# Bidirectional row recurrence, projection, normalization and a masked top-channel bottleneck with residual

A Trainium2 kernel in raw Bass, and a series of changes to it. Each change is traced through the code, then its result is given.

A recurrence walks the 96 rows in two directions: TensorE forms the gates in PSUM, ScalarE applies the gate functions and VectorE prepares the states. `projection` multiplies the rows by `wp` into `y` and measures them, and `residual` folds the norms, applies ReLU and ranks hidden channels per image, keeping 144. `gather` uses one-hot matmuls to pack the weights of the chosen channels into `wt`: 128 channels per image, and the last 16 of all eight images as a ninth unit, `ROW_B`. `bottleneck` takes the image in 12 chunks of 8 rows: `pw1`, a depthwise stage on TensorE or VectorE, `pw2` into `ps2` (the last group into `ps1`), then a masked product that an accumulating DMA adds to the output. Each phase gives each engine it uses its own instruction stream, and counted semaphores order the streams.

## The inputs

The reference program's inputs, by name, type and shape:

~~~text
x: float32 [8, 48, 96, 96]
L0_conv_w_f: float32 [192, 96, 3, 3]
L0_conv_b_f: float32 [192]
L0_conv_w_b: float32 [192, 96, 3, 3]
L0_conv_b_b: float32 [192]
L0_conv_w_proj: float32 [48, 96]
L0_conv_gamma: float32 [48]
L0_conv_beta: float32 [48]
L1_conv_w_pw1: float32 [288, 48]
L1_conv_bn1_g: float32 [288]
L1_conv_bn1_b: float32 [288]
L1_conv_bn1_m: float32 [288]
L1_conv_bn1_v: float32 [288]
L1_conv_w_dw: float32 [288, 1, 3, 3]
L1_conv_bnd_g: float32 [288]
L1_conv_bnd_b: float32 [288]
L1_conv_bnd_m: float32 [288]
L1_conv_bnd_v: float32 [288]
L1_conv_w_pw2: float32 [48, 288]
L1_conv_bn2_g: float32 [48]
L1_conv_bn2_b: float32 [48]
L1_conv_bn2_m: float32 [48]
L1_conv_bn2_v: float32 [48]
L1_conv_w_mask: float32 [1, 48]
L1_conv_b_mask: float32 [1]
L1_conv_w_sal: float32 [288, 48]
L1_conv_b_sal: float32 [288]
~~~

## The kernel

This version passes the check below. Parts that the changes do not touch are left out, as marked.

~~~python
from contextlib import ExitStack
import numpy as np
import concourse.bass as bass
from concourse import mybir
F32 = mybir.dt.float32
F32R = mybir.dt.float32r
I32 = mybir.dt.int32
BF16 = mybir.dt.bfloat16
ACT = mybir.ActivationFunctionType
ALU = mybir.AluOpType
AX = mybir.AxisListType
B, C, H, W = 8, 48, 96, 96
HB = B // 2
HC = 48
HID = 288
P = 128
LO, HI = 0, 64
PX = H * W
NH = HB * W
WP = W + 2
HG = 96
NG = HID // HG
TOPK = 144
EPS = 1e-5
S1, T1, TAP, SD, TD, W2, NPAR = 0, 1, 2, 11, 12, 13, 64
UNITS = 3
UC = 64
CH = 8
CPX = CH * W
NCH = H // CH
X1_PART = 16 * W
X_PARTS = HB * PX // X1_PART
KEPT = 3
KEPT_PX = 2 * B * W
CONSTS = 3 * P + HG + 2 * UNITS * UC
ROW_B = B
P_IMAGES = (0, 4, 1, 5, 2, 6)
D_UNITS = (ROW_B, 3, 7)
D_IMAGES = D_UNITS[1:]
GROUPS = (0, 1, 3, 2)
W_A = 0
W_B = W_A + HB * P
W_DG = W_B + HB * 32
W_P2 = W_DG + len(P_IMAGES) * 9 * 32
FOLDED = 2 + 64
W_D2 = W_P2 + len(P_IMAGES) * 2 * FOLDED
W_B2 = W_D2 + len(D_IMAGES) * 64
W_PRM = W_B2 + 8 * C + 16
W_PRB = W_PRM + 13 * (B + 1)
W_ZT = W_PRB + 4
WCOLS = W_ZT + 1
H1_PX = (CH + 2) * WP
SHARED = max(2 * KEPT * KEPT_PX, WCOLS + 5 * H1_PX + CPX)
def carved(shared, at, *shape):
    size = 1
    for n in shape:
        size *= n
# ... lines 58 to 63 left out
def at_least(eng, sem, value):
    if not isinstance(value, int) or value > 0:
        eng.wait_ge(sem, value)
def recurrence(nc, x_steps, w_gates, w_kinds, h_rows, x_lanes, x_parts, x_copied, h_kept, w_proj, wp, wp_loaded):
    STEPS = H
    SETS = 8
    FULL = B * WP
    XC = 16
    XR = C - XC
    KEEP = 40.0
    with ExitStack() as ctx:
        def sb(name, shape, dt=F32):
            return ctx.enter_context(nc.sbuf_tensor(name, shape, dt))
        def sem(name):
            return ctx.enter_context(nc.semaphore(name))
# ... lines 79 to 94 left out
        gates = [[ctx.enter_context(nc.psum_tensor(f"gates{p}{d}", [P, 2, 512], F32)) for d in range(2)] for p in range(2)]
# ... lines 96 to 112 left out
        def halves(p):
            return slice(HB * p, HB * p + HB)
        def lanes(d):
            return slice(HI * d, HI * d + HC)
        block = ctx.enter_context(nc.Block())
        def turns(eng, body):
            body(0, True, False)
            with eng.Fori(1, STEPS // 2 - 1) as i:
                body(i, False, False)
            body(STEPS // 2 - 1, False, True)
        def load_weights(eng, d):
            def src(row, lanes_by, count, tap, taps):
                a = w_gates[row:row + 1, 1 + tap, 2 * d:2 * d + 2, :]
                return bass.AP(tensor=a.tensor, offset=a.offset, ap=[[lanes_by * 28 * P, count]] + taps + [[1, 2 * P]])
# ... lines 127 to 131 left out
            for n in range(2):
                eng.dma_start(w_raw[base + n:base + 32:2, 3:6], src(even, 2, 16, 0, each)).then_inc(w_loaded[d], 16)
                eng.dma_start(w_raw[base + 32 + n:base + 64:2, 3:6], src(last, 1, 16, 0, each)).then_inc(w_loaded[d], 16)
            both = [[4 * P, 2]]
            eng.dma_start(w_raw[base:base + 32, 6], src(even, 2, 16, 0, both)).then_inc(w_loaded[d], 16)
            eng.dma_start(w_raw[base + 32:base + 64, 6], src(last, 1, 16, 0, both)).then_inc(w_loaded[d], 16)
            eng.dma_start(w_raw[base:base + 16, 7], src(even, 2, 16, 2, [])).then_inc(w_loaded[d], 16)
            eng.dma_start(w_raw[base + 16:base + 32, 7], src(last, 1, 16, 2, [])).then_inc(w_loaded[d], 16)
            eng.dma_start(w_raw[base + 32:base + 34, 7], w_gates[96:98, 0, 2 * d:2 * d + 2, :]).then_inc(w_loaded[d], 16)
        @block.sync
        def _(sp):
            def load_raw(t, e):
                for d in range(2):
                    a = x_steps[t, HI * d + XC:HI * d + C]
                    twice = bass.AP(tensor=a.tensor, offset=a.offset, ap=[[B * W, XR], [0, 2], [1, B * W]])
                    sp.dma_start(x_raw[e][HI * d:HI * d + HI].rearrange("p b w -> p (b w)"), twice).then_inc(raw_in[e], 16)
            def load_next(t, e):
                for d in range(2):
                    sp.dma_start(sig_o[e][HI * d + HC:HI * d + HI], x_steps[t, HI * d:HI * d + XC]).then_inc(next_in[e], 16)
            def shift(e):
                high = [x_both[e][HI * d:HI * d + HI:2].bitcast(F32).rearrange("p b w -> p (b w)") for d in range(2)]
                for d, a in enumerate(high):
                    own = x_taps[e][HI * d:HI * d + HI].bitcast(F32).rearrange("p b w -> p (b w)")[:, 0:FULL - 2]
                    two = bass.AP(tensor=a.tensor, offset=a.offset, ap=[a.ap[0], [1, 2], [1, FULL - 2]])
                    sp.dma_start(own, two).then_inc(taps_in[e], 16)
                for d, a in enumerate(high):
                    own = x_last[e][HI * d:HI * d + XR].bitcast(F32).rearrange("p b w -> p (b w)")
                    sp.dma_start(own, a).then_inc(last_in[e], 16)
            def store_h(i, e):
                for d in range(2):
# ... lines 162 to 166 left out
                    else:
                        to = h_rows[two, own, row]
                    sp.dma_start(to, h_new[e][own]).then_inc(h_stored[e], 16)
            load_raw(0, 0)
            sp.wait_ge(dve_clear, 1)
            a = w_kinds[0:1, 1, 0:1]
            ones = bass.AP(tensor=a.tensor, offset=a.offset, ap=[[4, HI], [1, 1]])
            sp.dma_start(minus[1:P:2], ones, allow_slow_non_contiguous=True).then_inc(minus_loaded, 16)
            for d in range(2):
                sp.dma_start(h_new[1][HI * d + HC:HI * d + HI], x_steps[0, HI * d:HI * d + XC]).then_inc(first_in, 16)
# ... lines 177 to 179 left out
            for e in range(2):
# ... lines 181 to 185 left out
                load_raw(2 + e, e)
            def body(i, first=False, raw=True, last=False):
                for e in range(2):
                    t = 2 * i + e
# ... lines 190 to 214 left out
        def _(pe):
            pe.wait_ge(w_high_ready, 2)
            pe.wait_ge(ones_ready, 2)
            def product(p, d, m, w, n, moving, start=False, stop=False):
                own = slice(HI * d, HI * d + HI)
                return nc.tensor.matmul(gates[p][d][:, m, 0:NH], w[own, n, m, :], moving[own], start=start, stop=stop)
# ... lines 221 to 270 left out
            def gate(out, p, d, m, col, func):
                at = slice(HI * d, HI * d + HC)
                return nc.scalar.activation(out[at], gates[p][d][col:col + HC, m, 0:NH].rearrange("p (b w) -> p b w", b=HB), func)
# ... lines 274 to 302 left out
            def cast_x(u, e, loaded):
                dve.wait_ge(raw_in[e], loaded)
                nc.vector.tensor_copy(x_both[e][:, :, 1:1 + W], x_raw[e][:]).then_inc(x_cast, 1)
            def finish_x(u, e):
                dve.wait_ge(x_cast, u + 1)
                nc.vector.scalar_tensor_tensor(x_both[e][:, :, 1:1 + W], x_both[e][:, :, 1:1 + W].bitcast(F32), minus[:, 0:1],
                                               x_raw[e][:], ALU.mult, ALU.add).then_inc(x_ready, 1)
            def split(q, e, p):
                b = halves(p)
                nc.vector.tensor_copy(state[1 - e][:, 0, b, 1:1 + W], h_new[e][:, b]).then_inc(hi_ready, 1)
                dve.wait_ge(hi_ready, q + 3)
                nc.vector.tensor_tensor(state[1 - e][:, 1, b, 1:1 + W], h_new[e][:, b],
                                        state[1 - e][:, 0, b, 1:1 + W].bitcast(F32), ALU.subtract).then_inc(lo_ready, 1)
# ... lines 316 to 400 left out
def projection(nc, h_rows, h_kept, wp, wp_loaded, y, stats):
    ROWS, BUFS = 2, 4
    TURN = ROWS * BUFS
    TURNS = H // TURN
    HERE = 2 * KEPT
    SHORT = -(-HERE // BUFS)
    with ExitStack() as ctx:
        def sem(name):
            return ctx.enter_context(nc.semaphore(name))
        h_in = [ctx.enter_context(nc.sbuf_tensor(f"h_in{n}", [P, ROWS, B, W], F32)) for n in range(BUFS)]
        ps = ctx.enter_context(nc.psum_tensor("proj", [P, TURN, 512], F32))
# ... lines 412 to 414 left out
        def pair_at(i, n):
            if isinstance(i, int) and BUFS * i + n < HERE:
                place = BUFS * i + n
                return place if place < KEPT else place - HERE + H // 2
            return i * BUFS + (n - KEPT)
        def row_at(i, k):
            return pair_at(i, k // ROWS) * ROWS + k % ROWS
        def loads_before(i, n):
            return i - sum(1 for j in range(SHORT) if BUFS * j + n < HERE)
        def turns(eng, body):
            for i in range(SHORT + 1):
                body(i)
            with eng.Fori(SHORT + 1, TURNS) as i:
                body(i)
        @block.sync
        def _(sp):
            def body(i):
                for n in range(BUFS):
                    if isinstance(i, int) and BUFS * i + n < HERE:
                        continue
                    if not isinstance(i, int) or loads_before(i, n):
                        sp.wait_ge(row_summed, TURN * (i - 1) + ROWS * (n + 1))
                    sp.dma_start(h_in[n][:], h_rows[pair_at(i, n)]).then_inc(h_loaded[n], 16)
            turns(sp, body)
        @block.tensor
        def _(pe):
            pe.wait_ge(wp_loaded, 16)
            def body(i):
                for k in range(TURN):
# ... lines 444 to 451 left out
                    for half in range(2):
                        mm = nc.tensor.matmul(ps[64 * half:64 * half + 64, k, 0:NH], wp[:],
                                              h[:, k % ROWS, HB * half:HB * half + HB, :],
                                              start=True, stop=True)
                    mm.then_inc(row_summed, 1)
            turns(pe, body)
        @block.scalar
        def _(act):
            def body(i):
                for k in range(TURN):
                    act.wait_ge(row_summed, TURN * i + k + 1)
                    nc.scalar.activation(y[:, :, bass.ds(row_at(i, k), 1), :],
                                         ps[:, k, 0:NH].rearrange("p (b r w) -> p b r w", b=HB, r=1),
                                         ACT.Identity).then_inc(row_kept, 1)
            turns(act, body)
        @block.vector
        def _(dve):
            def body(i):
                for k in range(TURN):
                    dve.wait_ge(row_kept, TURN * i + k + 1)
                    nc.vector.bn_stats(stats[:, bass.ds(row_at(i, k) * 6, 6)],
                                       y[:, :, bass.ds(row_at(i, k), 1), :]).then_inc(row_measured, 1)
            turns(dve, body)
            dve.wait_ge(row_measured, H)
def residual(nc, shared, y, stats, consts, norms, x_parts, x_copied, sums, folded, prefetch, w_mask, b_mask, mask_rows, masks_stored,
             cst, ws, bs, par, loaded, place, passes, ident32, half_of):
    PART = X1_PART
    PARTS = X_PARTS
    BUFS = 6
    BLOCK = 512
    BLOCKS = PX // BLOCK
    with ExitStack() as ctx:
        def sb(name, shape, dt=F32):
            return ctx.enter_context(nc.sbuf_tensor(name, shape, dt))
        def sem(name):
            return ctx.enter_context(nc.semaphore(name))
# ... lines 488 to 499 left out
        logits = ctx.enter_context(nc.psum_tensor("logits", [P, 2, BLOCK], F32))
# ... lines 501 to 514 left out
        ps_s = ctx.enter_context(nc.psum_tensor("ps_s", [P, NG, B], F32))
        ps_b = [ctx.enter_context(nc.psum_tensor(f"ps_b{n}", [P, 512], F32)) for n in range(2)]
        ps_p = ctx.enter_context(nc.psum_tensor("ps_p", [P, NG, B], F32))
        ps_z = ctx.enter_context(nc.psum_tensor("ps_z", [P, C], F32))
        ps_t = ctx.enter_context(nc.psum_tensor("ps_t", [P, B], F32))
# ... lines 520 to 526 left out
        def load(sp, i):
            sp.dma_start(x_in[i % BUFS][:], x_parts[i]).then_inc(x_loaded[i % BUFS], 16)
        def own(i):
            return y[:, i % HB].rearrange("p r w -> p (r w)")[:, i // HB * PART:(i // HB + 1) * PART]
        @block.sync
        def _(sp):
# ... lines 533 to 538 left out
            for half in range(2):
                lanes = slice(64 * half, 64 * half + 64)
                sp.dma_start(w_one[lanes, 31:32], w_mask[lanes, 64 * half:64 * half + 1],
                             allow_slow_non_contiguous=True).then_inc(mask_loaded, 16)
            sp.dma_start(limit[:, 0:1], b_mask).then_inc(mask_loaded, 16)
            for i in range(2, PARTS):
# ... lines 545 to 553 left out
        def _(dve):
            count = [0]
            def then(ins):
                count[0] += 1
                ins.then_inc(step, 1)
                dve.wait_ge(step, count[0])
# ... lines 560 to 568 left out
            nc.vector.tensor_scalar(ratio[:, 0:1], half_stat[:, 0:1], half_stat[:, 0:1], -1.0, ALU.mult,
                                    ALU.mult).then_inc(side_step, 1)
            dve.wait_ge(side_step, 2)
            then(nc.vector.tensor_tensor(nv[:, 0, 7:8], ratio[:, 0:1], half_stat[:, 1:2], ALU.add))
# ... lines 573 to 579 left out
            then(nc.vector.tensor_tensor(folded[:, 0, :], ratio[:], nv[:, 1, :], ALU.mult))
            nc.vector.tensor_tensor(tmp[:], folded[:, 0, :], nv[:, 3, :], ALU.mult).then_inc(side_step, 1)
            dve.wait_ge(side_step, 3)
            then(nc.vector.tensor_tensor(folded[:, 1, :], nv[:, 2, :], tmp[:], ALU.subtract))
            dve.wait_ge(mask_loaded, 48)
            nc.vector.tensor_scalar(limit[:, 1:2], limit[:, 0:1], -1.0, None, ALU.mult).then_inc(limit_ready, 1)
            for i in range(PARTS):
                dve.wait_ge(relued, i + 1)
# ... lines 588 to 591 left out
            dve.wait_ge(added, PARTS)
            nc.vector.tensor_reduce(sums[:], part_sums[:].rearrange("p (n b) -> p b n", b=HB), AX.X, ALU.add).then_inc(sums_ready, 1)
            def do(ins, wait=True):
                d[0] += 1
                ins.then_inc(dve_did, 1)
                if wait:
                    dve.wait_ge(dve_did, d[0])
            dve.wait_ge(loaded, 80)
            nc.vector.tensor_scalar(scales[:], ident[0:C, 0:C], folded[0:C, 0, 6:7], None, ALU.mult).then_inc(scales_ready, 1)
            for g in range(NG):
                do(nc.vector.tensor_copy(par[:, g, S1:T1 + 1], folded[0:HG, :, g]), False)
# ... lines 603 to 610 left out
                                               ALU.is_gt, ALU.add, accum_out=above[:, g, b:b + 1]), False)
                marks["counted", b] = d[0]
            dve.wait_ge(dve_did, d[0])
            do(nc.vector.tensor_scalar(chosen[:], above[:], float(TOPK), None, ALU.is_lt))
            marks["chosen"] = d[0]
            dve.wait_ge(limit_ready, 1)
            dve.wait_ge(logits_done, 1)
            nc.vector.tensor_scalar(masks, logits[:], limit[:, 1:2], None, ALU.is_ge).then_inc(masks_ready, 1)
            nc.vector.tensor_reduce(ident32[:], ident.rearrange("p (k c) -> p c k", k=4), AX.X, ALU.add)
            nc.vector.tensor_reduce(half_of[:], ident.rearrange("p (a g k) -> p g a k", a=2, g=4), AX.XY, ALU.add)
            dve.wait_ge(pe_did, marks_pe("places", 0))
            do(nc.vector.scalar_tensor_tensor(place[:], ps_p[0:HG], 1.0, chosen[:], ALU.add, ALU.mult))
            do(nc.vector.tensor_scalar(place[:], place[:], -1.0, None, ALU.add))
            do(nc.vector.tensor_reduce(most[:], ps_t[0:HG], AX.X, ALU.max))
            dve.wait_ge(scales_spread, 1)
            for g in range(NG):
                nc.vector.tensor_tensor(par[:, g, W2:W2 + C], par[:, g, W2:W2 + C], ps_z[0:HG], ALU.mult).then_inc(w2_scaled, 1)
            dve.wait_ge(w2_scaled, NG)
            do(nc.vector.tensor_scalar(passes[0:1, 0:1], most[0:1], float(TOPK), 1.0, ALU.is_gt, ALU.add))
        @block.scalar
        def _(act):
# ... lines 632 to 634 left out
            for i in range(PARTS):
                at = own(i)
                nc.scalar.activation(at, at, ACT.Relu, bias=folded[:, 1, 7:8],
                                     scale=folded[:, 0, 7:8]).then_inc(relued, 1)
            act.wait_ge(pe_did, 1)
            for g in range(NG):
                nc.scalar.activation(sal[:, g, :], ps_s[0:HG, g, :], ACT.Sigmoid, bias=bs[:, g:g + 1],
                                     scale=1.0 / PX).then_inc(act_did, 1)
            act.wait_ge(act_did, NG)
            for b in range(B):
# ... lines 645 to 650 left out
        def _(pe):
            pe.wait_ge(pairing_loaded, 16)
            pe.wait_ge(step, 3)
            nc.tensor.matmul(ps, pairing[:], moments[:], start=True, stop=True).then_inc(averaged, 1)
            pe.wait_ge(mask_loaded, 48)
            def block_of(j, pairs):
# ... lines 657 to 662 left out
                if j == BLOCKS - 1 and pairs[-1] == HB - 1:
                    mm.then_inc(logits_done, 1)
            for j in range(BLOCKS - 3):
                if j % 3 == 0:
# ... lines 667 to 669 left out
            for j in range(BLOCKS - 3, BLOCKS):
                block_of(j, (0, 1))
            def did(mm, name):
                mm.then_inc(pe_did, 1)
                t[0] += 1
                assert t[0] == marks_pe(*name), name
# ... lines 676 to 683 left out
            pe.wait_ge(scales_ready, 1)
            nc.tensor.matmul(ps_z[0:HG, :], ones[0:C, 0:HG], scales[:], start=True, stop=True).then_inc(scales_spread, 1)
            for b in range(B):
                pe.wait_ge(spread_ready, b + 1)
# ... lines 688 to 704 left out
        def _(pool):
            nc.gpsimd.memset(w_one[:], 0.0).then_inc(one_clear, 1)
def marks_pe(what, n):
    if what == "sal":
        return 1
    if what == "spread":
        return 2 + n
    if what == "places":
        return 2 + B
def gather(nc, shared, cst, par, w1, place, folded, packs, packs_stored, passes, ident32, half_of):
    ORDER = [pair + HB * half for pair in range(HB) for half in range(2)]
    FOLD = C + 2
    with ExitStack() as ctx:
        def sb(name, shape, dt=F32):
            return ctx.enter_context(nc.sbuf_tensor(name, shape, dt))
        def sem(name):
            return ctx.enter_context(nc.semaphore(name))
# ... lines 722 to 725 left out
        ps_w = [ctx.enter_context(nc.psum_tensor(f"ps_w{n}", [P, 512], F32)) for n in range(2)]
        ps_q = [ctx.enter_context(nc.psum_tensor(f"ps_q{n}", [P, 512], F32)) for n in range(2)]
        ps_tail = ctx.enter_context(nc.psum_tensor("ps_tail", [P, 512], F32))
# ... lines 729 to 733 left out
        ODD = len(P_IMAGES) // 2
        def odd_before(n):
            return min(max(n, 0) // 2, ODD)
        def tile(q):
            return spare if q else wt
        def repeated(ap, count):
            return bass.AP(tensor=ap.tensor, offset=ap.offset, ap=[ap.ap[0], [0, count]] + list(ap.ap[1:]))
# ... lines 741 to 752 left out
        def _(pool):
            def program(q):
                nc.gpsimd.memset(tile(q)[:, W_B:W_B + HB * 32], 0.0)
                nc.gpsimd.memset(tile(q)[:, W_P2:W_PRM], 0.0).then_inc(cleared, 1)
            program(0)
            n = pool.value_load(passes[0:1, 0:1], min_val=1, max_val=2)
            with pool.If(n > 1):
                program(1)
        @block.tensor
        def _(pe):
            def program(q):
                for k, b in enumerate(ORDER):
                    pair, half = b % HB, b // HB
                    if half == 0:
                        pe.wait_ge(onehot_ready, (B + 1) * q + k + 2)
                        at_least(pe, w1_copied, HB * q + pair - 1)
                        for g in range(NG):
                            for h in range(2):
                                mm = nc.tensor.matmul(ps_w[pair % 2][64 * h:64 * h + 64, 0:TOPK], w1[:, g, :],
                                                      onehot[:, g, pair + HB * h, :], start=(g == 0), stop=(g == NG - 1),
                                                      skip_group_check=True)
                        mm.then_inc(w1_gathered, 1)
                    at_least(pe, params_ready, B * q + k - 1)
                    at_least(pe, copied_out, (B - ODD) * q + max(k - 1, 0) - odd_before(k - 1))
                    at_least(pe, folds_copied, ODD * q + odd_before(k - 1))
                    for g in range(NG):
                        for m in range(2):
                            mm = nc.tensor.matmul(ps_q[k % 2][64 * m:64 * m + 64, 0:NPAR], onehot[:, g, b, 64 * m:64 * m + 64],
                                                  par[:, g, :], start=(g == 0), stop=(g == NG - 1), skip_group_check=True)
                    mm.then_inc(gathered, 1)
                at_least(pe, last_copied, q)
                pe.wait_ge(onehot_ready, (B + 1) * (q + 1))
                for turn in range(2):
                    for g in range(NG):
                        for i in range(HB):
                            lane = 32 * ((i + 2 * turn) % HB)
                            mm = nc.tensor.matmul(ps_tail[lane:lane + 32, NPAR * turn:NPAR * (turn + 1)],
                                                  onehot_b[:, g, i, :, :], par[:, g, :],
                                                  start=(g == 0), stop=(g == NG - 1), skip_group_check=True)
                mm.then_inc(tail_gathered, 1)
            n = pe.value_load(passes[0:1, 0:1], min_val=1, max_val=2)
            program(0)
# ... lines 795 to 797 left out
        def _(act):
            def program(q):
                act.wait_ge(cleared, q + 1)
                for pair in range(HB):
# ... lines 802 to 804 left out
                    for half in range(2):
                        own, to = slice(64 * half, 64 * half + 64), W_B + 32 * pair + 16 * half
                        last = nc.scalar.activation(tile(q)[own, to:to + 16], got[own, P:TOPK], ACT.Copy)
                    last.then_inc(w1_copied, 1)
                    if pair < ODD:
                        k = 2 * pair + 1
# ... lines 811 to 823 left out
        def _(dve):
            def program(q):
# ... lines 826 to 841 left out
                for k, b in enumerate(ORDER):
                    dve.wait_ge(gathered, B * q + k + 1)
                    got = ps_q[k % 2]
                    nc.vector.tensor_copy(w[:, W_PRM + 13 * b:W_PRM + 13 * b + 13], got[:, 0:W2]).then_inc(params_ready, 1)
                    if b in P_IMAGES:
                        u = P_IMAGES.index(b)
# ... lines 848 to 858 left out
                        to = W_DG + 32 * 9 * u
                        nc.vector.tensor_tensor(w[:, to:to + 32 * 9].rearrange("p (t k) -> p t k", t=9),
                                                repeated(ident32[:], 9), taps, ALU.mult).then_inc(diagonal, 1)
                    else:
                        u = D_IMAGES.index(b)
                        nc.vector.tensor_copy(w[:, W_D2 + 64 * u:W_D2 + 64 * u + C], got[:, W2:W2 + C]).then_inc(copied_out, 1)
                dve.wait_ge(tail_gathered, q + 1)
                nc.vector.tensor_copy(w[:, W_PRM + 13 * B:W_PRM + 13 * B + 13], ps_tail[:, 0:W2])
                for turn in range(2):
                    for g in range(4):
                        to = W_B2 + C * (4 * turn + g)
                        nc.vector.tensor_scalar(w[:, to:to + C], ps_tail[:, NPAR * turn + W2:NPAR * turn + W2 + C],
                                                half_of[:, g:g + 1], None, ALU.mult)
                for x in range(2):
                    for h in range(2):
                        own = slice(64 * h, 64 * h + 64)
                        turn = x ^ h
                        nc.vector.tensor_copy(w[own, W_PRB + 2 * x:W_PRB + 2 * x + 2],
                                              ps_tail[own, NPAR * turn + SD:NPAR * turn + TD + 1])
                if q == 0:
                    nc.vector.tensor_copy(w[:, W_ZT:W_ZT + 1], folded[:, 1, 6:7]).then_inc(last_copied, 1)
                else:
# ... lines 881 to 885 left out
def bottleneck(nc, shared, y, out_lanes, packs, passes, mask_rows, masks_stored):
    NP, ND, NZ = len(P_IMAGES) // 2, len(D_UNITS), len(GROUPS)
    JOBS = 9
    with ExitStack() as ctx:
        def sb(name, shape, dt=F32):
            return ctx.enter_context(nc.sbuf_tensor(name, shape, dt))
        def sem(name):
            return ctx.enter_context(nc.semaphore(name))
# ... lines 894 to 903 left out
        ps1 = ctx.enter_context(nc.psum_tensor("ps1", [P, 2, 512], F32))
        psd = ctx.enter_context(nc.psum_tensor("psd", [P, 4, 512], F32))
        ps2 = ctx.enter_context(nc.psum_tensor("ps2", [P, 2, 512], F32))
# ... lines 907 to 914 left out
        pw2_done, zm_done = sem("pw2_done"), sem("zm_done")
        def par(unit, col):
            return wt[:, W_PRM + 13 * unit + col:W_PRM + 13 * unit + col + 1]
        def rows(ap):
            return ap.rearrange("p (m r w) -> p m r w", m=2, w=W)
        def window(h1, tap):
            dy, dx = divmod(tap, 3)
            return h1[:, dy:dy + CH, dx:dx + W].rearrange("p (m r) w -> p m r w", m=2)
        def span(c, r):
            first, last = CH * c - 1 + 5 * r, CH * c + 4 + 5 * r
            lo, hi = max(first, 0), min(last, H)
            return lo, hi, 5 * r + lo - first
        FIRST_PAIR, SECOND_PAIR, DVE_PAIR, THIRD_PAIR = 0, 1, 3, 2
        AT = {SECOND_PAIR: 0, DVE_PAIR: 2, THIRD_PAIR: 4, FIRST_PAIR: 6}
        def job(c, slot, r=0):
            return 3 + JOBS * (c - 1 if slot == FIRST_PAIR else c) + AT[slot] + r if c or slot != FIRST_PAIR else r
        def job_b(c):
            return 2 + JOBS * c
        def group(c, g):
            return NZ * c + g
        ALL_JOBS = JOBS * NCH
        LATE = group(NCH - 1, NZ - 2)
        LAST = group(NCH - 1, NZ - 1)
        def bank_of(j, n):
            return (ps1[:, n], psd[:, n], psd[:, 2 + n])[j if j < 3 else 0]
        def sums_of(n):
            return ps1 if n == LAST else ps2
        ALL_D, ALL_P, ALL_Z = ND * NCH, NP * NCH, NZ * NCH
        def pair_of(b, c):
            return NP * c + P_IMAGES.index(b) // 2
        def h1_of(b, c):
            if b in P_IMAGES:
                return h1p[P_IMAGES.index(b) % 2 + 2 * (pair_of(b, c) % 2)]
            return h1d[(ND * c + D_UNITS.index(b)) % 2]
        def over_passes(eng, one_pass):
            one_pass(0)
            n = eng.value_load(passes[0:1, 0:1], min_val=1, max_val=2)
            with eng.If(n > 1):
                one_pass(1)
        block = ctx.enter_context(nc.Block())
        @block.sync
        def _(sp):
# ... lines 957 to 975 left out
            with sp.If(npass > 1):
                sp.wait_ge(out_added, 16 * (ALL_Z - 1))
                sp.wait_ge(late_added, 16)
                sp.dma_start(wt[:], packs).then_inc(w_in, 16)
                masks(1)
                sp.wait_ge(w_in, 32)
        @block.tensor
        def _(pe):
            def one_pass(o):
                J, D, PU, Z = ALL_JOBS * o, ALL_D * o, ALL_P * o, ALL_Z * o
                def begin(j, bank):
                    if j not in (1, 2):
                        at_least(pe, relu1_done, 2 * (J + j) + bank)
                def pw1(c, pair, r):
                    j = job(c, pair, r)
                    lo, hi, _ = span(c, r)
                    for half in range(2):
                        own = slice(64 * half, 64 * half + 64)
                        begin(j, half)
                        for part in range(2):
                            to, col = slice(64 * part, 64 * part + 64), W_A + P * pair + 64 * part
                            mm = nc.tensor.matmul(bank_of(j, half)[to, 0:(hi - lo) * W], wt[own, col:col + 64],
                                                  y[own, pair, lo:hi, :], start=True, stop=True, skip_group_check=True)
                    mm.then_inc(pw1_done, 1)
                def pw1_b(c):
                    for r in range(2):
                        lo, hi, _ = span(c, r)
                        begin(job_b(c), r)
                        for pair in range(HB):
                            mm = nc.tensor.matmul(bank_of(job_b(c), r)[32 * pair:32 * pair + 32, 0:(hi - lo) * W],
                                                  wt[:, W_B + 32 * pair:W_B + 32 * (pair + 1)],
                                                  y[:, pair, lo:hi, :], start=True, stop=True)
                    mm.then_inc(pw1_done, 1)
                def taps(c, k, these):
                    s = NP * c + k
# ... lines 1011 to 1025 left out
                    if these[-1] == 8:
                        mm.then_inc(taps_done, 1)
                def pw2(c, g):
                    n, pair = group(c, g), GROUPS[g]
# ... lines 1030 to 1034 left out
                    if pair < NP:
                        s = NP * c + pair
                        pe.wait_ge(relu2p_done, 2 * (PU + s) + 3)
                        for i in range(2):
                            for half in range(2):
                                for m in range(2):
                                    own = slice(64 * m, 64 * m + 64)
                                    to = W_P2 + FOLDED * (2 * (2 * pair + half) + i) + 2
                                    mm = nc.tensor.matmul(to_sums[64 * half:64 * half + 64, m, 0:NH], wt[own, to:to + 64],
                                                          h2p[(2 * s + half) % 3][own, i, :], start=(i == 0), stop=False,
                                                          skip_group_check=True)
                        mm.then_inc(h2p_read, 1)
                    else:
                        pe.wait_ge(relu2_done, D + ND * c + D_UNITS.index(pair + HB) + 2)
                        for m in range(2):
                            for half in range(2):
                                d = D_UNITS.index(pair + HB * half)
                                to = W_D2 + 64 * D_IMAGES.index(pair + HB * half)
                                nc.tensor.matmul(to_sums[64 * half:64 * half + 64, m, 0:NH], wt[:, to:to + 64],
                                                 acc[d][:, m * NH:(m + 1) * NH], start=True, stop=False,
                                                 skip_group_check=True)
                    if pair < NP:
                        pe.wait_ge(relu2_done, D + ND * c + 2)
                    for half in range(2):
                        for m in range(2):
                            own, to = slice(64 * m, 64 * m + 64), W_B2 + C * (4 * (m ^ (pair // 2)) + 2 * (pair % 2) + half)
                            mm = nc.tensor.matmul(to_sums[64 * half:64 * half + 64, m, 0:NH], wt[own, to:to + 64],
                                                  h2b[own, pair // 2, :], start=False, stop=True, skip_group_check=True)
                    mm.then_inc(pw2_done, 1)
                pe.wait_ge(w_in, 16 * o + 16)
                pw1(0, FIRST_PAIR, 0)
                pw1(0, FIRST_PAIR, 1)
                pw1_b(0)
                for c in range(NCH):
                    pw1(c, SECOND_PAIR, 0)
                    if c:
                        pw2(c - 1, 1)
# ... lines 1072 to 1106 left out
        def _(act):
# ... lines 1108 to 1112 left out
            def one_pass(o):
                J, D, PU, Z = ALL_JOBS * o, ALL_D * o, ALL_P * o, ALL_Z * o
                none = bass.AP(tensor=zero[:].tensor, offset=zero[:].offset, ap=[zero[:].ap[0], [0, W]])
                def clear_edge(h1, c, r):
                    if c == 0 and r == 0:
                        nc.scalar.activation(h1[:, 0, 1:1 + W], none, ACT.Copy)
                    if c == NCH - 1 and r == 1:
                        nc.scalar.activation(h1[:, CH + 1, 1:1 + W], none, ACT.Copy)
                def free(b, c):
                    if b in P_IMAGES:
                        act.wait_ge(taps_done, PU + max(pair_of(b, c) - 1, 0) + 1)
                    else:
                        d = ND * c + D_UNITS.index(b)
                        act.wait_ge(acc_done, D + max(d - 1, 0) + 1)
                        act.wait_ge(prod_done, D + max(d - 1, 0) + 1)
                def keep(b, c, r, bank):
                    h1 = h1_of(b, c)
                    lo, hi, first = span(c, r)
                    clear_edge(h1, c, r)
                    return nc.scalar.activation(h1[:, first:first + hi - lo, 1:1 + W],
                                                bank[:, 0:(hi - lo) * W].rearrange("p (r w) -> p r w", w=W), ACT.Relu,
                                                bias=par(b, T1), scale=par(b, S1))
                def relu1(c, pair, r):
                    j = job(c, pair, r)
                    act.wait_ge(pw1_done, J + j + 2)
                    for half in range(2):
                        b = pair + HB * half
                        if r == 0:
                            free(b, c)
                        keep(b, c, r, bank_of(j, half)).then_inc(relu1_done, 1)
                def relu1_b(c):
                    act.wait_ge(pw1_done, J + job_b(c) + 2)
                    free(ROW_B, c)
                    for r in range(2):
                        keep(ROW_B, c, r, bank_of(job_b(c), r)).then_inc(relu1_done, 1)
                def product(c, s, j):
                    d = ND * c + s
# ... lines 1150 to 1154 left out
                    nc.scalar.activation(rows(acc[s][:]), window(h1d[d % 2], 0), ACT.Copy,
                                         scale=par(D_UNITS[s], TAP)).then_inc(prod_done, 1)
                def relu2(c, s):
                    d = ND * c + s
                    act.wait_ge(acc_done, D + d + 2)
                    a = acc[s]
                    if s:
                        b = D_UNITS[s]
                        nc.scalar.activation(a[:], a[:], ACT.Relu, bias=par(b, TD), scale=par(b, SD)).then_inc(relu2_done, 1)
                        return
                    if c:
                        act.wait_ge(pw2_done, Z + group(c - 1, 3) + 2)
                    for x in range(2):
                        own, to = slice(64 * x, 64 * x + 64), slice(64 * (1 - x), 64 * (1 - x) + 64)
                        stays, moves = slice(NH * x, NH * x + NH), slice(NH * (1 - x), NH * (1 - x) + NH)
                        col = W_PRB + 2 * x
                        nc.scalar.activation(h2b[own, x, :], a[own, stays], ACT.Relu, bias=par(ROW_B, TD)[own],
                                             scale=par(ROW_B, SD)[own])
                        last = nc.scalar.activation(h2b[to, x, :], a[own, moves], ACT.Relu, bias=wt[own, col + 1:col + 2],
                                                    scale=wt[own, col:col + 1])
                    last.then_inc(relu2_done, 1)
                def relu2p(c, k, x):
                    s = NP * c + k
                    if x == 0:
                        act.wait_ge(taps_done, PU + s + 2)
                    at_least(act, h2p_read, PU + s - 1 + x)
                    for i in range(2):
                        col = W_P2 + FOLDED * (2 * (2 * k + x) + i)
                        last = nc.scalar.activation(h2p[(2 * s + x) % 3][:, i, :], psd[:, 2 * x + i, 0:NH], ACT.Relu,
                                                    bias=wt[:, col + 1:col + 2], scale=wt[:, col:col + 1])
                    last.then_inc(relu2p_done, 1)
                act.wait_ge(w_in, 16 * o + 16)
                relu1(0, FIRST_PAIR, 0)
# ... lines 1188 to 1223 left out
        def _(dve):
            dve.sem_inc(acc_done, 1)
            dve.sem_inc(zm_done, 1)
            def one_pass(o):
                D, Z = ALL_D * o, ALL_Z * o
                TAPS = 8
                def add_taps(c, s, these):
# ... lines 1231 to 1233 left out
                    for tap in these:
# ... lines 1235 to 1237 left out
                        nc.vector.scalar_tensor_tensor(a, window(h1d[d % 2], tap), par(D_UNITS[s], TAP + tap), a, ALU.mult,
                                                       ALU.add).then_inc(acc_done if tap == TAPS else chain, 1)
                def masked(c, g):
                    n = group(c, g)
# ... lines 1242 to 1246 left out
                    nc.vector.scalar_tensor_tensor(zm, sums_of(n)[:, :, 0:NH], wt[:, W_ZT:W_ZT + 1], m, ALU.add,
                                                   ALU.mult).then_inc(zm_done, 1)
                FIRST, SECOND = (1, 2, 3, 4), (5, 6, 7, 8)
                dve.wait_ge(w_in, 16 * o + 16)
# ... lines 1251 to 1268 left out
        def _(pool):
# ... lines 1270 to 1274 left out
            def one_pass(o):
                Z = ALL_Z * o
                for n in range(ALL_Z):
# ... lines 1278 to 1283 left out
                    pool.dma_start(out_lanes[:, at:at + CPX], (z_late if late else z)[0:HI + C],
                                   accum_op=ALU.add).then_inc(late_added if late else out_added, 16)
                pool.wait_ge(out_added, 16 * (ALL_Z - 1) * (o + 1))
                pool.wait_ge(late_added, 16 * (o + 1))
            over_passes(pool, one_pass)
def build(nc, x_steps, x_lanes, w_gates, w_kinds, w_proj, norms, consts, w_sal, b_sal, hid, w_pw1, w_mask, b_mask, out):
    h_rows = nc.dram_tensor("h_rows", [H // 2, P, 2, B, W], F32).ap()
    packs = nc.dram_tensor("packs", [P, WCOLS], F32).ap()
    mask_rows = nc.dram_tensor("mask_rows", [2, HB, PX], BF16).ap()
    x_parts = nc.dram_tensor("x_parts", [X_PARTS, P, X1_PART], F32).ap()
    with ExitStack() as ctx:
        def sb(name, shape, dt=F32):
            return ctx.enter_context(nc.sbuf_tensor(name, shape, dt))
        x_copied, wp_loaded = (ctx.enter_context(nc.semaphore(name)) for name in ("x_copied", "wp_loaded"))
# ... lines 1298 to 1304 left out
        packs_stored = ctx.enter_context(nc.semaphore("packs_stored"))
        masks_stored = ctx.enter_context(nc.semaphore("masks_stored"))
        y = sb("y", [P, HB, H, W])
        with ExitStack() as own:
            stats = own.enter_context(nc.sbuf_tensor("stats", [P, 6 * H], F32))
            projection(nc, h_rows, h_kept, wp, wp_loaded, y, stats)
            cst = own.enter_context(nc.sbuf_tensor("cst", [P, CONSTS], F32))
            par = own.enter_context(nc.sbuf_tensor("par", [HG, NG, NPAR], F32))
            w1 = own.enter_context(nc.sbuf_tensor("w1", [HG, NG, 64], F32))
            place = own.enter_context(nc.sbuf_tensor("place", [HG, NG, B], F32))
            ident32 = own.enter_context(nc.sbuf_tensor("ident32", [P, 32], F32))
            half_of = own.enter_context(nc.sbuf_tensor("half_of", [P, 4], F32))
            ws = own.enter_context(nc.sbuf_tensor("ws", [P, 2, NG, HG], F32))
            bs = own.enter_context(nc.sbuf_tensor("bs", [HG, NG], F32))
            loaded = own.enter_context(nc.semaphore("selection_loaded"))
            def prefetch(sp):
                for to, src in ((cst, consts), (ws, w_sal), (bs, b_sal), (par, hid), (w1, w_pw1)):
                    sp.dma_start(to[:], src).then_inc(loaded, 16)
            residual(nc, shared, y, stats, consts, norms, x_parts, x_copied, sums, folded, prefetch, w_mask, b_mask, mask_rows,
                     masks_stored, cst, ws, bs, par, loaded, place, passes, ident32, half_of)
            gather(nc, shared, cst, par, w1, place, folded, packs, packs_stored, passes, ident32, half_of)
        bottleneck(nc, shared, y, out, packs, passes, mask_rows, masks_stored)
def kernel(x, L0_conv_w_f, L0_conv_b_f, L0_conv_w_b, L0_conv_b_b, L0_conv_w_proj, L0_conv_gamma, L0_conv_beta,
# ... lines 1328 to 1333 left out
    def arr(a):
        return np.ascontiguousarray(a)
    def halves(a):
        out = np.zeros((P,) + a.shape[1:], np.float32)
        out[LO:LO + C] = a
        out[HI:HI + C] = a
        return out
# ... lines 1341 to 1415 left out
    args = [nc.dram_tensor(name, a.shape, mybir.dt.from_np(a.dtype), kind="ExternalInput").ap() for name, a in ins.items()]
    args.append(nc.dram_tensor("out", (HI + C, HB * PX), F32, kind="ExternalOutput").ap())
# ... lines 1418 to 1422 left out
~~~

## The check

Each version is built for the chip and then run in the instruction-level simulator with its race detector on. The run must end, and the outputs must be finite and agree with the reference within bounds. A version can fail by a data race (a PSUM bank conflict among them), a semaphore race, a deadlock, NaN or inf, wrong values, a read of memory that it has not written, or a refusal by the build. The simulator fills memory that was never written with NaN and refuses most reads of bytes that still belong to an earlier tile.

## Change 1, to the kernel above

~~~diff
--- before.py
+++ after.py
@@ -1046,20 +1046,23 @@
                         mm.then_inc(h2p_read, 1)
                     else:
                         pe.wait_ge(relu2_done, D + ND * c + D_UNITS.index(pair + HB) + 2)
-                        for m in range(2):
+                        for i in range(2):
                             for half in range(2):
-                                d = D_UNITS.index(pair + HB * half)
-                                to = W_D2 + 64 * D_IMAGES.index(pair + HB * half)
-                                nc.tensor.matmul(to_sums[64 * half:64 * half + 64, m, 0:NH], wt[:, to:to + 64],
-                                                 acc[d][:, m * NH:(m + 1) * NH], start=True, stop=False,
-                                                 skip_group_check=True)
+                                for m in range(2):
+                                    own = slice(64 * (m ^ i), 64 * (m ^ i) + 64)
+                                    d = D_UNITS.index(pair + HB * half)
+                                    to = W_D2 + 64 * D_IMAGES.index(pair + HB * half)
+                                    nc.tensor.matmul(to_sums[64 * half:64 * half + 64, m, 0:NH], wt[own, to:to + 64],
+                                                     acc[d][own, m * NH:(m + 1) * NH], start=(i == 0), stop=False,
+                                                     skip_group_check=True)
                     if pair < NP:
                         pe.wait_ge(relu2_done, D + ND * c + 2)
                     for half in range(2):
                         for m in range(2):
-                            own, to = slice(64 * m, 64 * m + 64), W_B2 + C * (4 * (m ^ (pair // 2)) + 2 * (pair % 2) + half)
+                            rows_of = 64 * (pair // 2 ^ m)
+                            own, to = slice(rows_of, rows_of + 64), W_B2 + C * (4 * m + 2 * (pair % 2) + half)
                             mm = nc.tensor.matmul(to_sums[64 * half:64 * half + 64, m, 0:NH], wt[own, to:to + 64],
-                                                  h2b[own, pair // 2, :], start=False, stop=True, skip_group_check=True)
+                                                  h2b[own, m, :], start=False, stop=True, skip_group_check=True)
                     mm.then_inc(pw2_done, 1)
                 pe.wait_ge(w_in, 16 * o + 16)
                 pw1(0, FIRST_PAIR, 0)
@@ -1164,13 +1167,11 @@
                         return
                     if c:
                         act.wait_ge(pw2_done, Z + group(c - 1, 3) + 2)
+                    nc.scalar.activation(h2b[:, 0, :], a[:, 0:NH], ACT.Relu, bias=par(ROW_B, TD), scale=par(ROW_B, SD))
                     for x in range(2):
                         own, to = slice(64 * x, 64 * x + 64), slice(64 * (1 - x), 64 * (1 - x) + 64)
-                        stays, moves = slice(NH * x, NH * x + NH), slice(NH * (1 - x), NH * (1 - x) + NH)
                         col = W_PRB + 2 * x
-                        nc.scalar.activation(h2b[own, x, :], a[own, stays], ACT.Relu, bias=par(ROW_B, TD)[own],
-                                             scale=par(ROW_B, SD)[own])
-                        last = nc.scalar.activation(h2b[to, x, :], a[own, moves], ACT.Relu, bias=wt[own, col + 1:col + 2],
+                        last = nc.scalar.activation(h2b[to, 1, :], a[own, NH:2 * NH], ACT.Relu, bias=wt[own, col + 1:col + 2],
                                                     scale=wt[own, col:col + 1])
                     last.then_inc(relu2_done, 1)
                 def relu2p(c, k, x):
~~~

The change splits the contraction of the `acc` matmuls in `pw2` into two 64-row passes and stores `h2b` by pixel half, with its `W_B2` reads re-indexed to suit. Two things are to be checked: whether matmuls from different row halves that accumulate into one bank of `to_sums` never write it at once, and whether each `h2b[own, m, :]` slice meets the `W_B2` rows of the same images.

For pair 3, `pw2` now issues four matmuls with `i = 0`, where bank `m` of `to_sums` is fed from rows `64 * m`. With `i = 1` the same banks and partitions are fed from rows `64 * (1 - m)`. So `ps2` bank `m = 0`, partitions 0 to 63, is written from `acc[1]` rows 0 to 63 and, four matmuls later, from rows 64 to 127. Both are 64x64 tiles of 384 columns. The only wait of this branch, on `relu2_done`, stands before the loop. The PSUM page of the Trainium skill says that different row tiles may not access one bank and quadrant at the same time, and that software must order them. Nothing does here, so the two writes race.

The tail repeats the fault for pair 2: `rows_of` is `64 * (1 - m)`, while its `h2p` matmuls fed bank `m` from rows `64 * m`. Pair 3 stands earlier in `GROUPS`.

`h2b` slot 1 is moved by 64 lanes, as turn 1 of `ps_tail` is, and block `4 * m` is turn `m`. Images and weights meet, but the race in `ps2` remains.

Verdict: it fails with a data race.

Result: the version failed with a data race.

~~~text
PsumBankConflict: PSUM bank conflict (core 0): PE WRITE(ps2) and the earlier PE WRITE(ps2) both use PSUM bank 6, partitions 0-31, and nothing orders them: the earlier instruction is PE instruction #11778 and engine PE is only synchronized with PE instructions through #11729. PSUM collision: two Tensor Engine matmuls from different row tiles (stationary operands at SBUF partitions 0 and 64, tiling mode 64x64) write the same PSUM bank quadrant (partitions 0-63 and 0-63) without ordering. The PE array runs different row tiles of one tiling mode concurrently; on trn2 this is NRT error 1004 (PSUM_COLLISION) at 4 or more fp32 columns per matmul and silently wrong sums at 1-2 columns. Order the two with a semaphore wait, or put them on different banks. (neuron-cc's scheduler fences such pairs, in a pass concourse does not run; Tile serializes the accesses to each PSUM bank.)
[cut]
~~~

## Change 2, to the kernel above

~~~diff
--- before.py
+++ after.py
@@ -617,7 +617,7 @@
             dve.wait_ge(logits_done, 1)
             nc.vector.tensor_scalar(masks, logits[:], limit[:, 1:2], None, ALU.is_ge).then_inc(masks_ready, 1)
             nc.vector.tensor_reduce(ident32[:], ident.rearrange("p (k c) -> p c k", k=4), AX.X, ALU.add)
-            nc.vector.tensor_reduce(half_of[:], ident.rearrange("p (a g k) -> p g a k", a=2, g=4), AX.XY, ALU.add)
+            nc.vector.tensor_reduce(half_of[:], ident.rearrange("p (i h k) -> p h i k", i=HB, h=2), AX.XY, ALU.add)
             dve.wait_ge(pe_did, marks_pe("places", 0))
             do(nc.vector.scalar_tensor_tensor(place[:], ps_p[0:HG], 1.0, chosen[:], ALU.add, ALU.mult))
             do(nc.vector.tensor_scalar(place[:], place[:], -1.0, None, ALU.add))
@@ -865,10 +865,10 @@
                 dve.wait_ge(tail_gathered, q + 1)
                 nc.vector.tensor_copy(w[:, W_PRM + 13 * B:W_PRM + 13 * B + 13], ps_tail[:, 0:W2])
                 for turn in range(2):
-                    for g in range(4):
-                        to = W_B2 + C * (4 * turn + g)
+                    for half in range(2):
+                        to = W_B2 + P * turn + 64 * half
                         nc.vector.tensor_scalar(w[:, to:to + C], ps_tail[:, NPAR * turn + W2:NPAR * turn + W2 + C],
-                                                half_of[:, g:g + 1], None, ALU.mult)
+                                                half_of[:, half:half + 1], None, ALU.mult)
                 for x in range(2):
                     for h in range(2):
                         own = slice(64 * h, 64 * h + 64)
@@ -1313,7 +1313,7 @@
             w1 = own.enter_context(nc.sbuf_tensor("w1", [HG, NG, 64], F32))
             place = own.enter_context(nc.sbuf_tensor("place", [HG, NG, B], F32))
             ident32 = own.enter_context(nc.sbuf_tensor("ident32", [P, 32], F32))
-            half_of = own.enter_context(nc.sbuf_tensor("half_of", [P, 4], F32))
+            half_of = own.enter_context(nc.sbuf_tensor("half_of", [P, 2], F32))
             ws = own.enter_context(nc.sbuf_tensor("ws", [P, 2, NG, HG], F32))
             bs = own.enter_context(nc.sbuf_tensor("bs", [HG, NG], F32))
             loaded = own.enter_context(nc.semaphore("selection_loaded"))
~~~

The change makes `half_of` a two-column mask and writes the `W_B2` tail weights as two 64-column blocks per turn instead of four `C`-wide blocks. Two things are to be checked: whether the columns and row masks that `pw2` reads at `W_B2` are those that `gather` now writes, and whether the new `half_of` selects, in every 32-row group, only the rows of one half.

`gather` now writes 48 columns at each of the offsets 0, 64, 128 and 192 from `W_B2`. `pw2` still reads 64 columns at `C * (4 * (m ^ (pair // 2)) + 2 * (pair % 2) + half)`, which is 0, 48, 96, 144 for turn 0 and 192, 240, 288, 336 for turn 1. Image 7 is pair 3, half 1. For `m = 0` it reads from 336, where only the zeros of the `memset` over `W_P2:W_PRM` stand, so its 16 tail channels are lost. For `m = 1` it reads from 144, which is inside the block of turn 1, half 0.

The new `half_of` is 1 where `(p // 16) % 2 == h`, so in each 32-row group it keeps one half. But `pw2` contracts 64 rows, which hold two pairs. At offset 0 the columns are right for pair 0, half 0, yet rows 0 to 15 and 32 to 47 both count: image 0 receives the tail of image 1 too. This second fault strikes first, in group 0. Every operand is finite, so the output is simply wrong.

Verdict: it gives wrong values.

Result: the version gave wrong values.

~~~text
output 0 (8, 48, 96, 96): relative error 6.422e-02 (under 2e-2 is asked for); farthest at (7, 29, 62, 38): 2.6741857528686523 for 1.458031415939331
~~~

## Change 3, to the kernel above

~~~diff
--- before.py
+++ after.py
@@ -992,10 +992,8 @@
                     for half in range(2):
                         own = slice(64 * half, 64 * half + 64)
                         begin(j, half)
-                        for part in range(2):
-                            to, col = slice(64 * part, 64 * part + 64), W_A + P * pair + 64 * part
-                            mm = nc.tensor.matmul(bank_of(j, half)[to, 0:(hi - lo) * W], wt[own, col:col + 64],
-                                                  y[own, pair, lo:hi, :], start=True, stop=True, skip_group_check=True)
+                        mm = nc.tensor.matmul(bank_of(j, half)[:, 0:(hi - lo) * W], wt[own, W_A + P * pair:W_A + P * (pair + 1)],
+                                              y[own, pair, lo:hi, :], start=True, stop=True)
                     mm.then_inc(pw1_done, 1)
                 def pw1_b(c):
                     for r in range(2):
~~~

The change replaces the two 64-column matmuls per half in `pw1` by one 128-column matmul, without `skip_group_check`. Two things are to be checked: whether the two halves' matmuls, on different rows of `wt`, always write different banks of `bank_of(j, half)`, and whether no accumulation group is still open in such a bank when `pw1` starts there.

In `pw1` the matmul of each `half` contracts rows `64 * half` and writes `bank_of(j, half)`: `psd[:, half]` for `j = 1`, and `ps1[:, half]` for `j = 0` and every `j` from 3 on. Each slot is 512 fp32, one 2 KiB bank, and `span` gives at most 5 rows, 480 columns. Rows 0 to 63 therefore always write slot 0 and rows 64 to 127 slot 1, across jobs too, so the two row tiles never share a bank. Column `W_A + P * pair + k` still lands on partition `k`.

Every matmul of `pw1` and `pw1_b` carries `start=True, stop=True` and leaves nothing open. `pw2` uses `ps1` only for `LAST`, and there opens its groups and closes them with `stop=True` in one call. `pw1` touches `psd` only at the head of `one_pass`, after `pe.wait_ge(w_in, 16 * o + 16)`. In the second pass SP issues that load after 47 and 1 output stores. The `pw2` groups of pairs 0 to 2 among them waited on `relu2p_done`, and `relu2p` on `taps_done`, which tap 8 raises. No group is open.

Verdict: it passes the check.

Result: the version passed the check.

## Change 4, to the kernel above

~~~diff
--- before.py
+++ after.py
@@ -865,10 +865,10 @@
                 dve.wait_ge(tail_gathered, q + 1)
                 nc.vector.tensor_copy(w[:, W_PRM + 13 * B:W_PRM + 13 * B + 13], ps_tail[:, 0:W2])
                 for turn in range(2):
-                    for g in range(4):
-                        to = W_B2 + C * (4 * turn + g)
+                    for half in range(2):
+                        to = W_B2 + P * turn + 64 * half
                         nc.vector.tensor_scalar(w[:, to:to + C], ps_tail[:, NPAR * turn + W2:NPAR * turn + W2 + C],
-                                                half_of[:, g:g + 1], None, ALU.mult)
+                                                half_of[:, half:half + 1], None, ALU.mult)
                 for x in range(2):
                     for h in range(2):
                         own = slice(64 * h, 64 * h + 64)
~~~

The change writes the `W_B2` tail weights in `gather` as two 64-column blocks per turn, using only the first two columns of `half_of`. Two things are to be checked: whether every `W_B2` column that `pw2` reads holds the weights of its pair and half, and whether `half_of[:, half:half + 1]` keeps the rows of that half for all four pairs.

The blocks that `gather` writes lie at offsets 0-47, 64-111, 128-175 and 192-239 from `W_B2`. The reads in `pw2` start at `C * (4 * (m ^ (pair // 2)) + 2 * (pair % 2) + half)`: 0, 48, 96 and 144 for turn 0, then 192, 240, 288 and 336 for turn 1. Only the read at 0 starts on its own block. The one at 48 meets 16 zero columns and then weights shifted by 16 channels, and those from 240 on meet zeros of the `memset`.

`half_of` still comes from `(a g k)` with `g=4`, so column `g` is 1 where `(p // 16) % 4 == g`. Column 0 keeps rows 0-15 and 64-79, column 1 rows 16-31 and 80-95. Rows 32-63 and 96-127, the odd pairs of either turn, are multiplied by zero, so images 1, 3, 5 and 7 have no tail weights anywhere. For `m = 1`, image 7 reads from 144, where rows 64-79 of turn 1 hold image 0's weights, against image 2's `h2b` rows. The output is finite and wrong.

Verdict: it gives wrong values.

Result: the version gave wrong values.

~~~text
output 0 (8, 48, 96, 96): relative error 4.844e-02 (under 2e-2 is asked for); farthest at (7, 5, 53, 2): 0.5702739953994751 for -0.3677806556224823
~~~

## Change 5, to the kernel above

~~~diff
--- before.py
+++ after.py
@@ -45,7 +45,7 @@
 FOLDED = 2 + 64
 W_D2 = W_P2 + len(P_IMAGES) * 2 * FOLDED
 W_B2 = W_D2 + len(D_IMAGES) * 64
-W_PRM = W_B2 + 8 * C + 16
+W_PRM = W_B2 + 2 * P
 W_PRB = W_PRM + 13 * (B + 1)
 W_ZT = W_PRB + 4
 WCOLS = W_ZT + 1
@@ -617,7 +617,7 @@
             dve.wait_ge(logits_done, 1)
             nc.vector.tensor_scalar(masks, logits[:], limit[:, 1:2], None, ALU.is_ge).then_inc(masks_ready, 1)
             nc.vector.tensor_reduce(ident32[:], ident.rearrange("p (k c) -> p c k", k=4), AX.X, ALU.add)
-            nc.vector.tensor_reduce(half_of[:], ident.rearrange("p (a g k) -> p g a k", a=2, g=4), AX.XY, ALU.add)
+            nc.vector.tensor_reduce(half_of[:], ident.rearrange("p (i h k) -> p h i k", i=HB, h=2), AX.XY, ALU.add)
             dve.wait_ge(pe_did, marks_pe("places", 0))
             do(nc.vector.scalar_tensor_tensor(place[:], ps_p[0:HG], 1.0, chosen[:], ALU.add, ALU.mult))
             do(nc.vector.tensor_scalar(place[:], place[:], -1.0, None, ALU.add))
@@ -865,10 +865,10 @@
                 dve.wait_ge(tail_gathered, q + 1)
                 nc.vector.tensor_copy(w[:, W_PRM + 13 * B:W_PRM + 13 * B + 13], ps_tail[:, 0:W2])
                 for turn in range(2):
-                    for g in range(4):
-                        to = W_B2 + C * (4 * turn + g)
+                    for half in range(2):
+                        to = W_B2 + P * turn + 64 * half
                         nc.vector.tensor_scalar(w[:, to:to + C], ps_tail[:, NPAR * turn + W2:NPAR * turn + W2 + C],
-                                                half_of[:, g:g + 1], None, ALU.mult)
+                                                half_of[:, half:half + 1], None, ALU.mult)
                 for x in range(2):
                     for h in range(2):
                         own = slice(64 * h, 64 * h + 64)
@@ -1055,11 +1055,10 @@
                                                  skip_group_check=True)
                     if pair < NP:
                         pe.wait_ge(relu2_done, D + ND * c + 2)
-                    for half in range(2):
-                        for m in range(2):
-                            own, to = slice(64 * m, 64 * m + 64), W_B2 + C * (4 * (m ^ (pair // 2)) + 2 * (pair % 2) + half)
-                            mm = nc.tensor.matmul(to_sums[64 * half:64 * half + 64, m, 0:NH], wt[own, to:to + 64],
-                                                  h2b[own, pair // 2, :], start=False, stop=True, skip_group_check=True)
+                    for m in range(2):
+                        lane = 32 * ((pair + 2 * m) % HB)
+                        mm = nc.tensor.matmul(to_sums[:, m, 0:NH], wt[lane:lane + 32, W_B2 + P * m:W_B2 + P * (m + 1)],
+                                              h2b[lane:lane + 32, m, :], start=False, stop=True, skip_group_check=True)
                     mm.then_inc(pw2_done, 1)
                 pe.wait_ge(w_in, 16 * o + 16)
                 pw1(0, FIRST_PAIR, 0)
@@ -1164,13 +1163,11 @@
                         return
                     if c:
                         act.wait_ge(pw2_done, Z + group(c - 1, 3) + 2)
+                    nc.scalar.activation(h2b[:, 0, :], a[:, 0:NH], ACT.Relu, bias=par(ROW_B, TD), scale=par(ROW_B, SD))
                     for x in range(2):
                         own, to = slice(64 * x, 64 * x + 64), slice(64 * (1 - x), 64 * (1 - x) + 64)
-                        stays, moves = slice(NH * x, NH * x + NH), slice(NH * (1 - x), NH * (1 - x) + NH)
                         col = W_PRB + 2 * x
-                        nc.scalar.activation(h2b[own, x, :], a[own, stays], ACT.Relu, bias=par(ROW_B, TD)[own],
-                                             scale=par(ROW_B, SD)[own])
-                        last = nc.scalar.activation(h2b[to, x, :], a[own, moves], ACT.Relu, bias=wt[own, col + 1:col + 2],
+                        last = nc.scalar.activation(h2b[to, 1, :], a[own, NH:2 * NH], ACT.Relu, bias=wt[own, col + 1:col + 2],
                                                     scale=wt[own, col:col + 1])
                     last.then_inc(relu2_done, 1)
                 def relu2p(c, k, x):
@@ -1313,7 +1310,7 @@
             w1 = own.enter_context(nc.sbuf_tensor("w1", [HG, NG, 64], F32))
             place = own.enter_context(nc.sbuf_tensor("place", [HG, NG, B], F32))
             ident32 = own.enter_context(nc.sbuf_tensor("ident32", [P, 32], F32))
-            half_of = own.enter_context(nc.sbuf_tensor("half_of", [P, 4], F32))
+            half_of = own.enter_context(nc.sbuf_tensor("half_of", [P, 2], F32))
             ws = own.enter_context(nc.sbuf_tensor("ws", [P, 2, NG, HG], F32))
             bs = own.enter_context(nc.sbuf_tensor("bs", [HG, NG], F32))
             loaded = own.enter_context(nc.semaphore("selection_loaded"))
~~~

The change repacks `W_B2` into one 128-column block per turn, stores `h2b` by pixel half, and gives each `pw2` tail one 32-row matmul per `m`. Two things are to be checked: whether tail matmuls never write a `to_sums` bank at once with matmuls from other rows, and whether lane `32 * ((pair + 2 * m) % HB)` holds the same pair in `h2b` and `W_B2`.

Bank `m` of `to_sums` is first filled by `h2p` matmuls of 64 rows by 64 columns (pairs 0 to 2) or by `acc` matmuls of 128 rows by 64 columns (pair 3). The tail is 32 rows by 128 columns, a tiling mode of its own. The PSUM page of the Trainium skill reports the collision for row tiles of one tiling mode. A group has two matmuls of the tail's mode: `m = 0` in bank 0 and `m = 1` in bank 1. Inside a group no two row tiles of one mode share a bank. Before the next group's tail in `ps2` stand that group's `start=True` matmuls, which overwrite what `masked` reads of this group. In the kernel above, which passes the check, that read already stands after this group's tail and before the overwrite, and the change leaves this order alone, so the two tails are ordered too.

`h2b[:, 0, :]` keeps pair `i` on lane `32 * i`; `h2b[to, 1, :]` moves it by 64, to `32 * ((i + 2) % 4)`. `gather` places it at `32 * ((i + 2 * turn) % HB)` with turn `m`, so all three equal `lane`. `half_of` is 1 where `(p // 16) % 2 == h`: columns 0-47 take the first 16 rows, columns 64-111 the others. The gaps are zero from the `memset`.

Verdict: it passes the check.

Result: the version passed the check.

## Change 6, on top of change 5

~~~diff
--- before.py
+++ after.py
@@ -992,10 +992,8 @@
                     for half in range(2):
                         own = slice(64 * half, 64 * half + 64)
                         begin(j, half)
-                        for part in range(2):
-                            to, col = slice(64 * part, 64 * part + 64), W_A + P * pair + 64 * part
-                            mm = nc.tensor.matmul(bank_of(j, half)[to, 0:(hi - lo) * W], wt[own, col:col + 64],
-                                                  y[own, pair, lo:hi, :], start=True, stop=True, skip_group_check=True)
+                        mm = nc.tensor.matmul(bank_of(j, half)[:, 0:(hi - lo) * W], wt[own, W_A + P * pair:W_A + P * (pair + 1)],
+                                              y[own, pair, lo:hi, :], start=True, stop=True)
                     mm.then_inc(pw1_done, 1)
                 def pw1_b(c):
                     for r in range(2):
~~~

The change replaces the two 64-column matmuls per half in `pw1` by one 128-column matmul, without `skip_group_check`. Two things are to be checked: whether every group that `pw2` or the taps open in `ps1` or `psd` is closed before `pw1` starts there, and whether the two halves' matmuls, on different rows of `wt`, always write different banks of `bank_of(j, half)`.

`pw2` selects `ps1` only where `n == LAST`, which is 47, pair 2. Its `h2p` matmuls open a group for each half and each `m`; in the same call the tail writes `to_sums[:, m, 0:NH]`, all 128 partitions, with `stop=True` for `m = 0` and `m = 1`. A `pw1` stands before or after that call, never inside it. In `psd` the taps accumulate, but `pw1` goes there only with `j = 1`, at the head of `one_pass` behind `pe.wait_ge(w_in, 16 * o + 16)`. The second value, 32, needs SP's load, issued after 47 and 1 output stores; the groups of pairs 0 to 2 among them waited on `relu2p_done`, and `relu2p` on `taps_done` of tap 8. All groups are closed.

The matmul of `half` contracts rows `64 * half` and writes slot `half` of `ps1`, or of `psd` for `j = 1`. A slot is 512 fp32, one bank, and at most 480 columns are used. Rows 0-63 thus keep to slot 0 and rows 64-127 to slot 1 in every job. The 128 columns from `W_A + P * pair` reach partitions 0-127 in order.

Verdict: it passes the check.

Result: the version passed the check.
